# A change to a kernel

A Trainium2 kernel in raw Bass. Each change is traced through the code before it is run; then its result is given, and at the end why.

## The inputs

The reference program's inputs, by name, type and shape:

~~~text
x: float32 [64, 256, 256]
adj: float32 [256, 256]
L0_gnn_W1: float32 [256, 512]
L0_gnn_W2: float32 [512, 1024]
L0_gnn_W3: float32 [1024, 256]
L1_gnn_W1: float32 [256, 128]
L1_gnn_b1: float32 [128]
L1_gnn_W2: float32 [128, 256]
L1_gnn_b2: float32 [256]
~~~

## The kernel

This version passes the check below. Parts that the changes do not touch are left out, as marked.

~~~python
from contextlib import ExitStack
import concourse.bass as bass
from concourse import mybir
F32 = mybir.dt.float32
ALU = mybir.AluOpType
ACT = mybir.ActivationFunctionType
AX = mybir.AxisListType
P = 128
N = 256
NB = N // P
LAST = N - 2
C0 = 16
# ... lines 13 to 25 stand in the diff
SLOTS2 = 8
LEVELS = 4
NEAR = 1e-12
DEFLATE = 0.45 * 8 * 2.0 ** -24 / 2 ** 0.5
def gnn_spectral_kernel(nc, x, adj, g_w1, g_w2, g_w3, s_w1, s_b1, s_w2, s_b2, out):
# ... lines 31 to 40 left out
    with ExitStack() as ctx:
        def sb(name, shape):
            return ctx.enter_context(nc.sbuf_tensor(name, shape, F32))
# ... lines 44 to 50 left out
        cut = sb("cut", [P, KS])
        cut0 = sb("cut0", [P, C0])
        points0 = sb("points0", [P, C0])
        cnt0 = sb("cnt0", [P, C0])
        found0 = sb("found0", [P, NB, 4])
        index = sb("index", [P, NB])
# ... lines 57 to 60 left out
        v2 = sb("v2", [P, F])
        c1 = sb("c1", [P, 1])
        c2 = sb("c2", [P, F])
        mhalf = sb("mhalf", [P, NB])
# ... lines 65 to 71 stand in the diff
        A = sb("A", [P, NB, N])
        tmp = sb("tmp", [P, NB, N])
        QT = sb("QT", [P, NB, N])
        V = sb("V", [P, NB, N])
# ... lines 76 to 91 left out
        root_s = sb("root_s", [P, 2])
        sc = sb("sc", [P, 12])
        Eb = sb("Eb", [P, N])
        Db = sb("Db", [P, N])
# ... lines 96 to 105 stand in the diff
        lo = sb("lo", [P, NB])
        step = sb("step", [P, 1])
        lam = sb("lam", [P, NB])
        ext = sb("ext", [P, 8])
# ... lines 110 to 120 stand in the diff
        early = sb("early", [P, 2 * N])
# ... lines 122 to 132 stand in the diff
        lev = sb("lev", [P, 6, NB, 16])
        sgn = sb("sgn", [P, 4, NB])
        thr = sb("thr", [P, 2])
        T = sb("T", [P, NB, N])
# ... lines 137 to 181 left out
        diag_ready, diag_rows, tri_v, sturm_v, vec_v = sem("diag_ready"), sem("diag_rows"), sem("tri_v"), sem("sturm_v"), sem("vec_v")
# ... lines 183 to 188 left out
        w_ready, ln2_p, bias_rows = sem("w_ready"), sem("ln2_p"), sem("bias_rows")
        unit, evac, x1_ready, x1_saved = sem("unit"), sem("evac"), sem("x1_ready"), sem("x1_saved")
        ln2_v, h2_ready = sem("ln2_v"), sem("h2_ready")
        turned, turned_saved, projected, proj_saved = (
# ... lines 193 to 199 stand in the diff
        def blocks(k0):
# ... lines 201 to 215 stand in the diff
        NU = len(UNITS)
        AT = {n: i for i, n in enumerate(UNITS)}
        SIZE = {"agg": 4, "hid": 4, "agg2": 4, "hid2": 8, "g3": 16, "res": 4}
        PARTS = {"agg": 1, "hid": 1, "agg2": 1, "hid2": 2, "g3": 4, "res": 1}
# ... lines 220 to 234 stand in the diff
            return [i for i, m in slot if m == (2 if UNITS[i][0] == "hid" else SIZE[UNITS[i][0]]) - 1]
        @block.sync
        def _(sp):
            sp.dma_start(adj_sb[:, :, :], adj.rearrange("(b p) n -> p b n", p=P)).then_inc(load_adj, 16)
# ... lines 239 to 242 left out
            sp.dma_start(c2[:, :], s_b2.rearrange("(o n) -> o n", o=1).to_broadcast([P, F])).then_inc(load_w, 16)
            def load(dst, sems, pair):
                for j in range(2):
                    sp.dma_start(dst[:, j, :, :], xrows[bass.ds(2 * pair + j, 1), :, :, :]
                                 .rearrange("o p b f -> p (o b) f")).then_inc(sems[j], 16)
            def save_pair(pair):
                sp.wait_ge(x1_ready, 2 * pair + 3)
                for j in range(2):
                    sp.dma_start(x1rows[bass.ds(2 * pair + j, 1), :, :, :].rearrange("o p b f -> p (o b) f"),
# ... lines 252 to 257 left out
            with sp.Fori(0, PAIRS - 2) as t:
# ... lines 259 to 264 left out
            def load_one(b, slot):
                sp.dma_start(xin[:, slot, :, :], x1rows[bass.ds(b, 1), :, :, :]
                             .rearrange("o p b f -> p (o b) f")).then_inc(load_x1[slot], 16)
            def store_one(b, slot):
                sp.wait_ge(fin_ready, b + 2)
                sp.dma_start(outrows[bass.ds(b, 1), :, :, :].rearrange("o p b f -> p (o b) f"),
# ... lines 271 to 275 left out
            with sp.Fori(0, B // SLOTS2 - 1) as t:
# ... lines 277 to 282 left out
        def _(pool):
# ... lines 284 to 289 left out
            for i, value in enumerate((-1.0 / F, 1.0 / F, LN_EPS, -1.0)):
                pool.memset(coef[:, i, :], value).then_inc(consts, 1)
            for i, first in enumerate(FROM_ONE):
                pool.memset(primer[:, i:i + 1], 0.0).then_inc(first, 1)
            pool.wait_ge(consts, 10)
            pool.affine_select(out=ident[:, :, :], in_=ident[:, :, :], compare_op=ALU.not_equal, fill=1.0, base=0,
                               pattern=[[P, NB], [-1, N]], channel_multiplier=1).then_inc(consts, 1)
            pool.affine_select(out=below[:, :, :], in_=below[:, :, :], compare_op=ALU.is_gt, fill=0.0, base=0,
                               pattern=[[P, NB], [-1, N]], channel_multiplier=1).then_inc(consts, 1)
            pool.iota(cut[:, :], pattern=[[1, KS]], base=1, channel_multiplier=0,
                      allow_small_or_imprecise_dtypes=True).then_inc(consts, 1)
            pool.iota(cut0[:, :], pattern=[[1, C0]], base=1, channel_multiplier=C0,
                      allow_small_or_imprecise_dtypes=True).then_inc(consts, 1)
            pool.iota(index[:, :], pattern=[[P, NB]], base=0, channel_multiplier=1,
                      allow_small_or_imprecise_dtypes=True).then_inc(consts, 1)
            pool.wait_ge(consts, CONSTS)
            def keep_reflector(k, b0):
                pool.wait_ge(v_ready, k + 1)
                pool.tensor_copy(Eb[:, bass.ds(k, 1)], sc[:, 4:5])
                pool.tensor_copy(V[:, b0:NB, bass.ds(k, 1)].squeeze(2), v[:, b0:NB]).then_inc(v_saved, 1)
# ... lines 310 to 326 left out
                pool.wait_ge(load_xr[j], 16 * pair + 16)
                pool.wait_ge(evac, NU * pair + AT["res", j, 0] + 2)
                pool.tensor_tensor(xres[:, j, :, :], xres[:, j, :, :], res[:, j, :, :], ALU.add).then_inc(x1_ready, 1)
# ... lines 330 to 336 stand in the diff
                        if s in LN_AT:
                            ln_minus_mean(t + 1, LN_AT.index(s))
                        if s - 2 in LN_AT:
                            ln_scale(t + 1, LN_AT.index(s - 2))
# ... lines 341 to 346 left out
            for l in range(TREE):
# ... lines 348 to 350 left out
                pool.affine_select(out=first_halves, in_=whole, compare_op=ALU.is_ge, fill=0.0, base=-half,
# ... lines 352 to 354 left out
                pool.affine_select(out=first_halves, in_=first_halves, compare_op=ALU.is_ge, fill=0.0,
                                   base=2 * half - 1, pattern=[[2 * half, P // (2 * half)], [0, half]],
# ... lines 357 to 359 left out
            for l in range(TREE):
                pool.tensor_tensor(crossed[:, l, :, :], gramV[:, :, :],
                                   halves[:, l, :].unsqueeze(1).to_broadcast([P, 2, P]), ALU.mult).then_inc(crossed_s, 1)
            with pool.Fori(WITH_STEPS, PAIRS - 1) as t:
# ... lines 364 to 380 left out
            with pool.Fori(0, PAIRS) as t:
# ... lines 382 to 384 left out
        def _(act):
# ... lines 386 to 418 left out
                    act.wait_ge(x1_ready, 2 * pair + j + 1)
                act.activation(dst.rearrange("p a n -> p (a n)"), ring[i % 4][:, :],
                               ACT.Relu if stage in ("hid", "hid2") else ACT.Copy).then_inc(evac, 1)
# ... lines 422 to 429 stand in the diff
                        step_root(k, columns(k0))
                        for i in completed(work_beside[s - 1][1]) if s else []:
                            evacuate(t, i)
                        for j, at in enumerate(LN_AT):
                            if 0 <= s - at < 6 and (s - at) % 2 == 0:
                                LN[(s - at) // 2](t + 1, j)
                        for i in completed(work_beside[s][0]):
                            evacuate(t, i)
                    for i in completed(work_beside[-1][1]):
# ... lines 439 to 463 left out
            def pair_body(pair, more, joins=False):
                for f, (i, part, parts) in enumerate(FRAGS):
# ... lines 466 to 473 left out
            with act.Fori(WITH_STEPS, FIRST_ROUND) as t:
                pair_body(t, True)
            pair_body(FIRST_ROUND, True, True)
            with act.Fori(FIRST_ROUND + 1, PAIRS - 2) as t:
# ... lines 478 to 507 left out
            with act.Fori(0, B // SLOTS2 - 1) as t:
# ... lines 509 to 513 left out
        def _(dve):
            count = [0]
            def link(ins):
                count[0] += 1
                ins.then_inc(setup_v, 1)
                dve.wait_ge(setup_v, count[0])
# ... lines 520 to 528 left out
            link(dve.tensor_reduce(small[:, 0, :], A[:, :, :], AX.X, ALU.add))
            link(dve.tensor_tensor(tmp[:, :, :], adjT[:, :, :], adj_sb[:, :, :], ALU.add))
            link(dve.tensor_reduce(small[:, 1, :], tmp[:, :, :], AX.X, ALU.add))
            link(dve.tensor_tensor(small[:, 1, :], small[:, 1, :], small[:, 0, :], ALU.subtract))
            dve.tensor_scalar(small[:, 2, :], small[:, 1, :], 1e-30, None, ALU.max).then_inc(deg_ready, 1)
            dve.wait_ge(deg_root, 1)
            link(dve.reciprocal(small[:, 4, :], small[:, 3, :]))
# ... lines 536 to 552 left out
            def householder(k, k0, bl):
                b0, c0 = bl[0], columns(k0)
                def done(i):
                    dve.wait_ge(house_v, HOUSE * k + i + 1)
                def at(ins):
                    ins.then_inc(house_v, 1)
                half, inv_len, h_, beta, inv_h, head, scaled, uq, turn_w = (sc[:, i:i + 1] for i in range(1, 10))
                square, length = root_s[:, 0:1], root_s[:, 1:2]
                here = bass.ds(k + 1, 1)
                alpha = xr[:, here]
                done(0)
                dve.wait_ge(xrow, k + 1)
                at(dve.tensor_copy(xr[:, c0:N], p_x[:, c0:N]))
                done(1)
# ... lines 567 to 569 left out
                at(ins)
                at(dve.tensor_scalar(half, alpha, 0.0, 0.5, ALU.is_ge, ALU.subtract))
                dve.wait_ge(root, k + 1)
                at(dve.reciprocal(inv_len, length))
                done(3)
                at(dve.tensor_tensor(scaled, length, half, ALU.mult))
                at(dve.tensor_tensor(uq, square, half, ALU.mult))
                done(6)
                dve.wait_ge(v_saved, k + 1)
                at(dve.scalar_tensor_tensor(beta, inv_len, uq, scaled, ALU.mult, ALU.add))
                done(7)
                dve.scalar_tensor_tensor(qcol[:, b0:NB], A[:, b0:NB, here].squeeze(2), beta, pc[:, b0:NB],
                                         ALU.mult, ALU.add).then_inc(q_ready, 1)
                dve.scalar_tensor_tensor(v[:, b0:NB], ident[:, b0:NB, here].squeeze(2), beta, xc[:, b0:NB],
                                         ALU.mult, ALU.add).then_inc(v_ready, 1)
                at(dve.tensor_scalar(h_, alpha, beta, beta, ALU.add, ALU.mult))
                at(dve.tensor_scalar(head, alpha, beta, None, ALU.add))
                at(dve.tensor_scalar(alpha, alpha, beta, None, ALU.add))
                done(8)
                at(dve.reciprocal(inv_h, h_))
                done(11)
                dve.wait_ge(v_ready, k + 1)
                at(dve.tensor_scalar(vn[:, b0:NB], v[:, b0:NB], inv_h, -1.0, ALU.mult, ALU.mult))
                dve.wait_ge(q_ready, k + 1)
                at(dve.tensor_scalar(qn[:, b0:NB], qcol[:, b0:NB], inv_h, -1.0, ALU.mult, ALU.mult))
                dve.wait_ge(qrow, k + 1)
                at(dve.scalar_tensor_tensor(prods[:, NB - 1, c0:N], p_q[:, c0:N], 1.0, xr[:, c0:N],
                                            ALU.mult, ALU.mult, accum_out=uq))
                done(13)
                at(dve.scalar_tensor_tensor(col[:, b0:NB], vn[:, b0:NB], p_q[:, here],
                                            A[:, b0:NB, here].squeeze(2), ALU.mult, ALU.add))
                done(14)
                at(dve.tensor_scalar(turn_w, uq, inv_h, inv_h, ALU.mult, ALU.mult))
                done(16)
                at(dve.scalar_tensor_tensor(w[:, b0:NB], v[:, b0:NB], turn_w, qn[:, b0:NB], ALU.mult, ALU.add))
                done(17)
                at(dve.scalar_tensor_tensor(col[:, b0:NB], w[:, b0:NB], head, col[:, b0:NB], ALU.mult, ALU.add))
                done(18)
                dve.tensor_tensor(xc[:, b0:NB], col[:, b0:NB], below[:, b0:NB, here].squeeze(2),
# ... lines 609 to 612 left out
                at(ins)
                done(19)
                for b in bl:
                    ins = dve.scalar_tensor_tensor(A[:, b, c0:N], xr[:, c0:N], w[:, b:b + 1], A[:, b, c0:N],
                                                   ALU.mult, ALU.add)
# ... lines 618 to 624 stand in the diff
            for k in TAIL:
                householder(k, k, range(NB - 1, NB))
            dve.wait_ge(house_v, HOUSE * LAST + 1)
            dve.tensor_tensor(tmp[:, :, :], A[:, :, :], ident[:, :, :], ALU.mult).then_inc(diag_ready, 1)
            dve.wait_ge(diag_rows, 1)
            link(dve.tensor_copy(Db[:, :], p_q[:, 0:N]))
# ... lines 631 to 633 left out
            link(dve.tensor_tensor(ne2[:, :], Eb[:, :], Eb[:, :], ALU.mult))
            link(dve.tensor_scalar(ne2[:, :], ne2[:, :], 1e-30, -1.0, ALU.max, ALU.mult))
# ... lines 636 to 639 left out
            link(dve.tensor_tensor(tmp[:, 0, :], Db[:, :], pad[:, :], ALU.subtract))
            link(dve.tensor_tensor(tmp[:, 1, :], Db[:, :], pad[:, :], ALU.add))
            link(dve.tensor_reduce(ext[:, 0:1], tmp[:, 0, :], AX.X, ALU.min))
            link(dve.tensor_reduce(ext[:, 1:2], tmp[:, 1, :], AX.X, ALU.max))
            link(dve.tensor_tensor(ext[:, 2:3], ext[:, 1:2], ext[:, 0:1], ALU.subtract))
            link(dve.tensor_scalar(ext[:, 3:4], ext[:, 2:3], 5e-4, 1e-6, ALU.mult, ALU.add))
            link(dve.tensor_tensor(ext[:, 4:5], ext[:, 0:1], ext[:, 3:4], ALU.subtract))
# ... lines 647 to 693 stand in the diff
                link(dve.scalar_tensor_tensor(dgs[:, :], gramV[:, a, :], 1.0, ident[:, 0, 0:P], ALU.mult, ALU.mult,
                                              accum_out=dg[:, a:a + 1]))
            link(dve.tensor_scalar(dg[:, 0:2], dg[:, 0:2], 0.5, 1e-36, ALU.mult, ALU.max))
            link(dve.reciprocal(dg[:, 2:4], dg[:, 0:2]))
# ... lines 698 to 702 left out
            for q in range(4):
                for a in range(NB):
                    ins = dve.tensor_scalar(flat(tmp), ps[q][:, :], index[:, a:a + 1], None, ALU.is_le, ALU.add,
                                            accum_out=found0[:, a, q:q + 1])
                    link(ins)
# ... lines 708 to 735 stand in the diff
            dve.wait_ge(t_saved, JOINS)
            lam_all = lam[:, :].unsqueeze(1).to_broadcast([P, N, NB])
# ... lines 738 to 769 stand in the diff
            link(dve.tensor_reduce(gmin[:, :], gam[:, :, :].rearrange("p i a -> p a i"), AX.X, ALU.min))
            for b in range(NB):
                link(dve.tensor_scalar(hot[:, b, :], gam[:, :, b], gmin[:, b:b + 1], None, ALU.is_equal))
            link(dve.tensor_scalar(pad[:, :], Eb[:, :], -1.0, None, ALU.mult))
            link(dve.memset(mul_up[:, :, :], 0.0))
            link(dve.memset(mul_dn[:, :, :], 0.0))
            for b in range(NB):
                link(dve.tensor_tensor(mul_up[:, b, 0:N - 1], Rfb[:, 0:N - 1, b], pad[:, 0:N - 1], ALU.mult))
                link(dve.tensor_tensor(mul_dn[:, b, 1:N], Rfb[:, 0:N - 1, NB + b][:, ::-1], pad[:, 0:N - 1], ALU.mult))
            for b in range(NB):
                link(dve.tensor_tensor_scan(up[:, b, ::-1], mul_up[:, b, ::-1], hot[:, b, ::-1], 0.0, ALU.mult, ALU.add))
                link(dve.tensor_tensor_scan(dn[:, b, :], mul_dn[:, b, :], hot[:, b, :], 0.0, ALU.mult, ALU.add))
            link(dve.tensor_tensor(Z[:, :, :], up[:, :, :], dn[:, :, :], ALU.add))
            link(dve.tensor_tensor(Z[:, :, :], Z[:, :, :], hot[:, :, :], ALU.subtract))
            link(dve.tensor_tensor(Zsq[:, :, :], Z[:, :, :], Z[:, :, :], ALU.mult))
            dve.tensor_reduce(nrm[:, 0, :], Zsq[:, :, :], AX.X, ALU.add).then_inc(z_root_in, 1)
            dve.wait_ge(z_root, 1)
            link(dve.reciprocal(nrm[:, 2, :], nrm[:, 1, :]))
# ... lines 788 to 790 left out
            for b in range(NB):
                link(dve.tensor_tensor(T[:, b, :], ident[:, b, :], Db[:, :], ALU.mult))
# ... lines 793 to 798 left out
            for b in range(NB):
                link(dve.tensor_scalar(delta[:, b, :], lamrow[:, :], lam[:, b:b + 1], None, ALU.subtract))
            link(dve.tensor_tensor(tmp[:, :, :], delta[:, :, :], delta[:, :, :], ALU.mult))
            link(dve.tensor_scalar(tmp[:, :, :], tmp[:, :, :], NEAR, None, ALU.add))
            link(dve.reciprocal(winv[:, :, :], tmp[:, :, :]))
# ... lines 804 to 807 left out
            for n in range(REFINE):
                dve.wait_ge(gram, 2 * n + 1)
                link(dve.tensor_copy(flat(up), ps[2][:, :]))
                dve.tensor_tensor(flat(R), flat(ident), ps[1][:, :], ALU.subtract).then_inc(tz_ready, 1)
# ... lines 812 to 825 left out
            for level in range(LEVELS, -1, -1):
                nodes = 2 ** level
                size = N // nodes
                mass = lev[:, 0, :, 0:nodes]
                link(dve.tensor_reduce(mass, Zsq[:, :, :].rearrange("p a (m s) -> p a m s", s=size), AX.X, ALU.add))
                link(dve.tensor_reduce(sgn[:, 0, :], mass, AX.X, ALU.max))
                link(dve.tensor_tensor(mass, mass, sgn[:, 0, :].unsqueeze(2).to_broadcast([P, NB, nodes]),
                                       ALU.is_equal))
                t1, t2 = lev[:, 1, :, 0:nodes], lev[:, 2, :, 0:nodes]
                if level == LEVELS:
                    link(dve.tensor_tensor(t1, Z[:, :, 0:N:size], mass, ALU.mult))
                    link(dve.tensor_reduce(sgn[:, 1, :], t1, AX.X, ALU.add))
# ... lines 838 to 840 left out
                m = size // 2
                link(dve.tensor_tensor(t1, Z[:, :, m - 1:N:size], Eabs[:, m - 1:N:size].unsqueeze(1)
                                       .to_broadcast([P, NB, nodes]), ALU.mult))
                link(dve.tensor_tensor(t2, Z[:, :, m:N:size], Eb[:, m - 1:N:size].unsqueeze(1)
                                       .to_broadcast([P, NB, nodes]), ALU.mult))
                link(dve.tensor_tensor(t1, t1, t2, ALU.add))
                link(dve.tensor_tensor(t1, t1, mass, ALU.mult))
                link(dve.tensor_reduce(sgn[:, 1, :], t1, AX.X, ALU.add))
                link(dve.tensor_scalar(sgn[:, 2, :], sgn[:, 1, :], 0.0, 2.0, ALU.is_lt, ALU.mult))
# ... lines 850 to 852 left out
                link(dve.tensor_tensor(sgn[:, 2, :], sgn[:, 2, :], sgn[:, 3, :], ALU.subtract))
# ... lines 854 to 867 left out
            link(dve.tensor_reduce(usum[:, :], U[:, :, :], AX.X, ALU.add))
            for b in range(NB):
                link(dve.tensor_scalar(shift[:, b, :], c2[:, :], usum[:, b:b + 1], None, ALU.mult))
            def statistics(j, slot, turn):
                dve.wait_ge(load_x1[slot], 16 * turn + 16)
# ... lines 873 to 881 left out
            def save_spec(pair, j):
                dve.wait_ge(spectral, 2 * pair + j + 1)
                dve.tensor_tensor(spec[:, j, :, :],
                                  p2[j][1][:, NB * HS:2 * NB * HS].rearrange("p (a d) -> p a d", a=NB),
                                  floor.unsqueeze(1).to_broadcast([P, NB, HS]), ALU.max).then_inc(spec_saved, 1)
# ... lines 887 to 893 left out
            def body(pair, q, more, turn):
# ... lines 895 to 898 left out
                if more:
                    after = (q + 2) % (SLOTS2 // 2)
                    dve.wait_ge(ln2_v, 4 * NB * (pair + 2))
                    for j in range(2):
                        statistics(j, 2 * after + j, turn + (q + 2) // (SLOTS2 // 2))
# ... lines 904 to 923 left out
            with dve.Fori(0, B // SLOTS2 - 1) as t:
# ... lines 925 to 929 left out
        def _(pe):
# ... lines 931 to 937 left out
            def row(dst, col, bl):
                for b in bl:
                    ins = pe.transpose(dst[:, P * b:P * b + P], col(b).to_broadcast([P, P]), ident[:, 0, 0:P])
# ... lines 941 to 943 left out
            def group(dst, terms):
                return [(dst, a, b, n == 0, n == len(terms) - 1) for n, (a, b) in enumerate(terms)]
            def unit_matmuls(i):
# ... lines 947 to 949 left out
                if stage == "agg":
                    return sum([group(half[f], [(h[:, j, b, P * f:P * f + P], weightT[:, b, :]) for b in range(NB)])
# ... lines 952 to 954 left out
                if stage == "agg2":
                    return sum([group(half[c], [(hid[:, j, b, P * (2 * q + c):P * (2 * q + c) + P], weightT[:, b, :])
                                                for b in range(NB)]) for c in range(2)], [])
                if stage == "hid2":
                    return sum([group(half[c], [(w2[:, d, P * (2 * q + c):P * (2 * q + c) + P], agg2T[:, j, d, :])
                                                for d in range(H1B)]) for c in range(2)], [])
                if stage == "g3":
                    return sum([group(half[m], [(hid2T[:, j, d, P * m:P * m + P], w3[:, d, :]) for d in range(H2B)])
                                for m in range(NB)], [])
                return sum([group(half[m], [(weightT[:, b, P * m:P * m + P], g3[:, j, b, :]) for b in range(NB)])
                            for m in range(NB)], [])
            BEFORE = {"hid": "agg", "agg2": "hid", "hid2": "agg2", "g3": "hid2", "res": "g3"}
            def unit_waits(pair, i):
                stage, j, _ = UNITS[i]
# ... lines 969 to 971 left out
                else:
                    need = max(n for n, (st, jj, _) in enumerate(UNITS) if st == BEFORE[stage] and jj == j)
                    pe.wait_ge(evac, NU * pair + max(need, i - 4) + 2)
            def work(pair, i, first, last):
                if first == 0:
                    unit_waits(pair, i)
                mms = unit_matmuls(i)
                for dst, a, b, start, stop in mms[first:last]:
                    ins = pe.matmul(dst, a, b, start=start, stop=stop)
                if last == len(mms):
# ... lines 982 to 988 left out
                row(p_x, lambda b: xc[:, b:b + 1], bl).then_inc(xrow, 1)
            def step_q(k, bl):
                pe.wait_ge(q_ready, k + 1)
# ... lines 992 to 1000 stand in the diff
                        step_x(k, bl)
                        for i, m in work_beside[s][0]:
                            work(t, i, m, m + 1)
                        step_q(k, bl)
                        for i, m in work_beside[s][1]:
# ... lines 1006 to 1012 left out
            pe.matmul(p_x[:, 5:6], A[:, NB - 1, N - 2:N - 1].to_broadcast([P, P]), ident[:, NB - 1, N - 1:N],
# ... lines 1014 to 1019 left out
            for n, (b, a) in enumerate(((0, 0), (1, 0), (1, 1))):
                ins = pe.transpose(ps[2][:, P * n:P * n + P], V[:, b, P * a:P * a + P], ident[:, 0, 0:P])
            ins.then_inc(gram_v, 1)
            with pe.Fori(WITH_STEPS, FIRST_ROUND) as t:
# ... lines 1024 to 1026 left out
            for c in range(C0):
                ins = pe.transpose(ps[c // 4][:, P * (c % 4):P * (c % 4) + P], cnt0[:, c:c + 1].to_broadcast([P, P]),
# ... lines 1029 to 1051 left out
            def first_rows(_):
                pe.wait_ge(t_saved, 2 * TREE)
                pe.matmul(ps[0][:, 0:N], Tt[:, 0, 0, :], VT[:, 0:2, :].rearrange("p a n -> p (a n)"), start=True, stop=True).then_inc(t_made, 1)
            def first_applied(_):
# ... lines 1056 to 1060 left out
            def second_rows(_):
                pe.wait_ge(t_saved, 2 * TREE + 2)
                pe.matmul(ps[0][:, 0:N], V[:, 1, P:2 * P], QT[:, 1, :], start=True, stop=True).then_inc(t_made, 1)
            def second_solved(_):
                pe.wait_ge(t_saved, 2 * TREE + 3)
                pe.matmul(ps[0][:, N:2 * N], Tt[:, 0, 1, :], M2[:, :], start=True, stop=True).then_inc(t_made, 1)
            def second_applied(_):
# ... lines 1068 to 1072 left out
            for f in range(len(FRAGS)):
# ... lines 1074 to 1076 left out
                fragment(FIRST_ROUND, f)
            with pe.Fori(FIRST_ROUND + 1, PAIRS - 2) as t:
# ... lines 1079 to 1100 left out
            def ztz(n):
                pe.wait_ge(tz_ready, n + 1)
                product(ps[0], Zt, up).then_inc(gram, 1)
# ... lines 1104 to 1107 left out
            def eigenvectors(_):
# ... lines 1109 to 1111 left out
                pe.matmul(ps[3][:, N:2 * N], c1[:, 0:1].to_broadcast([P, P]), v2[:, :], start=True, stop=True)
                pe.transpose(ps[3][:, 0:P], c1[:, 0:1].to_broadcast([P, P]), ident[:, 0, 0:P]).then_inc(bias_rows, 1)
# ... lines 1114 to 1116 left out
            BETWEEN = dict(zip(range(REFINE_AT, 2 * len(FRAGS), REFINE_EVERY), between))
# ... lines 1118 to 1136 left out
            def second(pair, s, more):
                for j in range(2):
                    pe.wait_ge(turned_saved, 2 * pair + j + 1)
                    run(sum([group(p2[j][1][:, HS * r:HS * r + HS],
                                   [(h2T[:, j, f, P * r:P * r + P], v1[:, f, :]) for f in range(FB)])
                             for r in range(NB)], [])).then_inc(projected, 1)
                for j in range(2):
                    pe.wait_ge(proj_saved, 2 * pair + j + 1)
                    run(sum([group(p2[j][1][:, HS * (NB + m):HS * (NB + m) + HS],
# ... lines 1146 to 1153 left out
                for j in range(2):
                    pe.wait_ge(back_saved, 2 * pair + j + 1)
                    pe.wait_ge(fin_ready, 2 * pair + 1)
                    run(sum([group(p2[j][3][:, F * m:F * m + F], [(backT[:, j, P * m:P * m + P], v2[:, :])])
# ... lines 1158 to 1160 left out
            with pe.Fori(0, PAIRS // 2 - 1) as t:
# ... lines 1162 to 1167 left out
def kernel(**inputs):
# ... lines 1169 to 1174 left out
    for name in _INS:
        a = _np.ascontiguousarray(inputs[name])
        arrays[f"in_{name}_dram"] = a
        args.append(nc.dram_tensor(f"in_{name}_dram", a.shape, _mybir.dt.from_np(a.dtype), kind="ExternalInput").ap())
    for i, (shape, dtype) in enumerate(_OUTS):
        dt = _mybir.dt.from_np(_np.dtype(dtype))
        args.append(nc.dram_tensor(f"out_{i}_dram", shape, dt, kind="ExternalOutput").ap())
# ... lines 1182 to 1184 left out
~~~

## The check

Each version is built for the chip and then run in the instruction-level simulator with its race detector on. The run must end, and the outputs must be finite and agree with the reference within bounds. A version can fail by a data race, a semaphore race, a deadlock, NaN or inf, wrong values, a read of memory that it has not written, or a refusal by the build. The simulator fills memory that was never written with NaN and refuses most reads of bytes that still belong to an earlier tile.

## Change 1, to the kernel above

~~~diff
--- before.py
+++ after.py
@@ -13,13 +13,10 @@
 KS = 20
 ROUNDS = 2
 REFINE = 2
-UNROLL = 15
+ROUNDS_OF = 16
+TWO_WAY = P // ROUNDS_OF
 LN_EPS = 1e-5
 HOUSE = 20
-TURN = 4 * UNROLL + 4
-STURM0 = TURN * ((N - 1) // UNROLL) + 5
-STURM = STURM0 + 4
-VTURN = 3 * UNROLL + 4
 CONSTS = 15
 TREE = 7
 JOINS = 2 * TREE + 5
@@ -65,7 +62,6 @@
         coef = sb("coef", [P, 4, NB])
         tiny = sb("tiny", [P, 1])
         pad = sb("pad", [P, N])
-        guard = sb("guard", [P, 2 * NB])
         adj_sb = sb("adj_sb", [P, NB, N])
         adjT = sb("adjT", [P, NB, N])
         weightT = sb("weightT", [P, NB, N])
@@ -96,10 +92,9 @@
         ne2 = sb("ne2", [P, N])
         Eabs = sb("Eabs", [P, N])
         points = sb("points", [P, NB, KS])
-        piv = sb("piv", [P, UNROLL + 1, NB * KS])
-        negs = sb("negs", [P, UNROLL, NB * KS])
-        nec = sb("nec", [P, UNROLL])
-        pinv = sb("pinv", [P, NB * KS])
+        negs = sb("negs", [P, ROUNDS_OF * 2 * NB * KS])
+        pinv = sb("pinv", [P, 2, NB * KS])
+        meet = sb("meet", [P, 3, NB * KS])
         cnt = sb("cnt", [P, NB * KS])
         below_j = sb("below_j", [P, NB, KS])
         found = sb("found", [P, NB])
@@ -110,11 +105,8 @@
         before_y = sb("before_y", [P, 2 * N])
         Y = before_y[:, :].rearrange("p (n b) -> p n b", b=NB)
         Gn, Rn = before_y[:, 0:N].rearrange("p (a n) -> p a n", a=2), before_y[:, N:2 * N]
-        qc = sb("qc", [P, UNROLL + 1, 2 * NB])
-        rc = sb("rc", [P, UNROLL, 2 * NB])
-        nefc = sb("nefc", [P, UNROLL, 2 * NB])
         shared = sb("shared", [P, 12 * N])
-        NEfb, Qfb, Rfb = (shared[:, 4 * N * i:4 * N * i + 4 * N].rearrange("p (n c) -> p n c", c=2 * NB) for i in range(3))
+        Qfb, Rfb = (shared[:, 4 * N * i:4 * N * i + 4 * N].rearrange("p (n c) -> p n c", c=2 * NB) for i in range(2))
         crossed = shared[:, 0:TREE * N].rearrange("p (l a n) -> p l a n", l=TREE, a=2)
         VT = shared[:, TREE * N + TREE * P:12 * N].rearrange("p (a n) -> p a n", a=3)
         halves = shared[:, TREE * N:TREE * N + TREE * P].rearrange("p (l n) -> p l n", l=TREE)
@@ -122,11 +114,9 @@
         gam = early[:, :].rearrange("p (n b) -> p n b", b=NB)
         M2, Xn = early[:, 0:N], early[:, N:2 * N]
         gmin = sb("gmin", [P, NB])
-        hot = sb("hot", [P, NB, N])
-        mul_up = sb("mul_up", [P, NB, N])
-        mul_dn = sb("mul_dn", [P, NB, N])
-        up = sb("up", [P, NB, N])
-        dn = sb("dn", [P, NB, N])
+        ahead = sb("ahead", [P, 5 * NB * N])
+        hot, mul_up, mul_dn, up, dn = (ahead[:, NB * N * i:NB * N * (i + 1)].rearrange("p (b n) -> p b n", b=NB)
+                                       for i in range(5))
         Z = sb("Z", [P, NB, N])
         Zsq = sb("Zsq", [P, NB, N])
         nrm = sb("nrm", [P, 6, NB])
@@ -193,7 +183,7 @@
             sem("turned"), sem("turned_saved"), sem("projected"), sem("proj_saved"))
         spectral, spec_saved, back, back_saved = sem("spectral"), sem("spec_saved"), sem("back"), sem("back_saved")
         s_out, fin_ready, shifted, stored = sem("s_out"), sem("fin_ready"), sem("shifted"), sem("stored")
-        LN_AT = (2, 8)
+        LN_AT = (1, 5)
         FROM_ONE = (v_saved, house_v, sturm_v, vec_v, evac, x1_ready, fin_ready)
         primer = sb("primer", [P, len(FROM_ONE)])
         block = ctx.enter_context(nc.Block())
@@ -201,15 +191,14 @@
             return range(1 if k0 + 1 >= P else 0, NB)
         def columns(k0):
             return max(k0, P) if k0 + 1 >= P else k0
-        WIDE, LONG, NARROW = (7, 4), (7, 3), (5, 3)
-        GROUPS = [(0, 2, 14, WIDE), (2, 4, 14, WIDE), (4, 6, 14, WIDE), (6, 8, 14, WIDE), (8, 9, 15, LONG),
-                  (9, 11, 18, NARROW), (11, 13, 18, NARROW), (13, 16, 18, NARROW)]
+        GROUPS = [(0, 3, 10, 0.64), (3, 7, 11, 0.64), (7, 10, 12, 0.64), (10, 11, 12, 0.64), (11, 12, 13, 0.64),
+                  (12, 19, 13, 0.62), (19, 21, 14, 0.62)]
         WITH_STEPS = GROUPS[-1][1]
         FIRST_STEP = [sum((b - a) * n for a, b, n, _ in GROUPS[:g]) for g in range(len(GROUPS))]
         TAIL = range(FIRST_STEP[-1] + (GROUPS[-1][1] - GROUPS[-1][0]) * GROUPS[-1][2], LAST)
         PAIRS = B // 2
         REFINE_AT, REFINE_EVERY, TURN_AT, VECTORS_AT = 14, 4, 56, 60
-        FIRST_ROUND = WITH_STEPS + 4
+        FIRST_ROUND = WITH_STEPS + 2
         UNITS = [(s, j, q) for s, parts in
                  (("agg", 1), ("hid", NB), ("agg2", H1B // 2), ("hid2", H2B // 2), ("g3", 1), ("res", 1))
                  for j in range(2) for q in range(parts)]
@@ -220,15 +209,13 @@
         FRAGS = [(i, p, PARTS[st]) for i, (st, _, _) in enumerate(UNITS) for p in range(PARTS[st])]
         WORK = [(i, m, SIZE[st] // (2 if st == "hid" else SIZE[st])) for i, (st, _, _) in enumerate(UNITS)
                 for m in range(2 if st == "hid" else SIZE[st])]
-        def beside(steps, slots):
-            filled = [[[] for _ in slots] for _ in range(steps)]
-            at_slot, room = 0, slots[0]
+        def beside(steps, share):
+            filled = [([], []) for _ in range(steps)]
+            total, done = sum(size for _, _, size in WORK), 0
             for i, m, size in WORK:
-                while room <= 0:
-                    at_slot += 1
-                    room += slots[at_slot % len(slots)]
-                filled[at_slot // len(slots)][at_slot % len(slots)].append((i, m))
-                room -= size
+                step, place = divmod(done * steps / total, 1)
+                filled[int(step)][int(place >= share)].append((i, m))
+                done += size
             return filled
         REFLECTORS_AT = 10
         def completed(slot):
@@ -330,7 +317,7 @@
             for j in range(2):
                 ln_minus_mean(0, j)
                 ln_scale(0, j)
-            for (first, last, steps, slots), k0 in zip(GROUPS, FIRST_STEP):
+            for (first, last, steps, share), k0 in zip(GROUPS, FIRST_STEP):
                 with pool.Fori(first, last) as t:
                     for s in range(steps):
                         keep_reflector(steps * t + (k0 - steps * first) + s, blocks(k0)[0])
@@ -422,8 +409,8 @@
             for j in range(2):
                 for part in LN:
                     part(0, j)
-            for (first, last, steps, slots), k0 in zip(GROUPS, FIRST_STEP):
-                work_beside = beside(steps, slots)
+            for (first, last, steps, share), k0 in zip(GROUPS, FIRST_STEP):
+                work_beside = beside(steps, share)
                 with act.Fori(first, last) as t:
                     for s in range(steps):
                         k = steps * t + (k0 - steps * first) + s
@@ -618,7 +605,7 @@
                 at(ins)
             dve.wait_ge(house_v, 1)
             dve.tensor_tensor(xc[:, :], A[:, :, 0], below[:, :, 0], ALU.mult).then_inc(col_ready, 1)
-            for (first, last, steps, slots), k0 in zip(GROUPS, FIRST_STEP):
+            for (first, last, steps, share), k0 in zip(GROUPS, FIRST_STEP):
                 with dve.Fori(first, last) as t:
                     for s in range(steps):
                         householder(steps * t + (k0 - steps * first) + s, k0, blocks(k0))
@@ -647,47 +634,63 @@
             for b in range(NB):
                 link(dve.tensor_copy(lo[:, b:b + 1], ext[:, 4:5]))
             link(dve.scalar_tensor_tensor(step[:, :], ext[:, 3:4], 2.0, ext[:, 2:3], ALU.mult, ALU.add))
-            def sturm_counts(base, pts, chains, width):
-                W = chains * width
+            sturm = [1]
+            def sturm_counts(pts, W):
+                size = ROUNDS_OF * 2 * W
+                piv = [ahead[:, size * i:size * i + size].rearrange("p (c d w) -> p c d w", c=ROUNDS_OF, d=2)
+                       for i in range(2)]
+                signs = negs[:, 0:size].rearrange("p (c d w) -> p c d w", c=ROUNDS_OF, d=2)
                 def at(ins):
                     ins.then_inc(sturm_v, 1)
-                dve.wait_ge(sturm_v, base)
-                at(dve.tensor_scalar(piv[:, UNROLL, 0:W], pts, Db[:, 0:1], -1.0, ALU.subtract, ALU.mult))
-                at(dve.memset(negs[:, :, 0:W], 0.0))
-                dve.wait_ge(sturm_v, base + 2)
-                at(dve.tensor_scalar(negs[:, 0, 0:W], piv[:, UNROLL, 0:W], 0.0, None, ALU.is_lt))
-                with dve.Fori(0, (N - 1) // UNROLL) as g:
-                    turn = base + 3 + TURN * g
-                    dve.wait_ge(sturm_v, turn)
-                    at(dve.tensor_scalar(nec[:, :], ne2[:, bass.ds(g * UNROLL, UNROLL)], 1.0, None, ALU.mult))
-                    at(dve.tensor_copy(piv[:, 0, 0:W], piv[:, UNROLL, 0:W]))
-                    dve.wait_ge(sturm_v, turn + 2)
-                    at(dve.tensor_tensor(piv[:, 1:UNROLL + 1, 0:W],
-                                         Db[:, bass.ds(g * UNROLL + 1, UNROLL)].unsqueeze(2)
-                                         .to_broadcast([P, UNROLL, W]),
-                                         pts.unsqueeze(1).to_broadcast([P, UNROLL, W]), ALU.subtract))
-                    for c in range(UNROLL):
-                        for a in range(chains):
-                            lane = slice(a * width, a * width + width)
-                            dve.wait_ge(sturm_v, turn + 3 + (4 * c - chains + a + 1 if c else 0))
-                            ins = dve.reciprocal(pinv[:, lane], piv[:, c, lane])
-                            ins.then_inc(sturm_v, 2 // chains)
-                        for a in range(chains):
-                            lane = slice(a * width, a * width + width)
-                            dve.wait_ge(sturm_v, turn + 3 + 4 * c + (a + 1) * 2 // chains)
-                            ins = dve.scalar_tensor_tensor(piv[:, c + 1, lane], pinv[:, lane], nec[:, c:c + 1],
-                                                           piv[:, c + 1, lane], ALU.mult, ALU.add)
-                            ins.then_inc(sturm_v, 2 // chains)
-                    dve.wait_ge(sturm_v, turn + TURN - 1)
-                    at(dve.scalar_tensor_tensor(negs[:, :, 0:W], piv[:, 1:UNROLL + 1, 0:W], 0.0, negs[:, :, 0:W],
-                                                ALU.is_lt, ALU.add))
-                dve.wait_ge(sturm_v, base + STURM0 - 2)
-                at(dve.tensor_reduce(cnt[:, 0:W], negs[:, :, 0:W].rearrange("p i c -> p c i"), AX.X, ALU.add))
+                    sturm[0] += 1
+                    return sturm[0]
+                def minus_points(g):
+                    i, n = ROUNDS_OF * g, ROUNDS_OF if g < TWO_WAY else 1
+                    for d, diag in ((0, Db[:, i:i + n]), (1, Db[:, N - n - i:N - i][:, ::-1])):
+                        ins = dve.tensor_tensor(piv[g % 2][:, 0:n, d, :],
+                                                diag.unsqueeze(2).to_broadcast([P, n, W]),
+                                                pts.unsqueeze(1).to_broadcast([P, n, W]), ALU.subtract)
+                        made = at(ins)
+                    return made
+                dve.wait_ge(sturm_v, sturm[0])
+                at(dve.memset(signs, 0.0))
+                ready = minus_points(0)
+                pivot_made, counted = [ready, ready], ready
+                for g in range(TWO_WAY):
+                    for c in range(ROUNDS_OF):
+                        if c == 2:
+                            dve.wait_ge(sturm_v, counted)
+                            minus_points(g + 1)
+                        i = ROUNDS_OF * g + c
+                        here = piv[g % 2][:, c, :, :]
+                        there = piv[g % 2][:, c + 1, :, :] if c + 1 < ROUNDS_OF else piv[(g + 1) % 2][:, 0, :, :]
+                        inverse_made = [0, 0]
+                        for d in range(2):
+                            dve.wait_ge(sturm_v, pivot_made[d])
+                            inverse_made[d] = at(dve.reciprocal(pinv[:, d, 0:W], here[:, d, :]))
+                        for d, off in ((0, i), (1, N - 2 - i)):
+                            dve.wait_ge(sturm_v, inverse_made[d])
+                            pivot_made[d] = at(dve.scalar_tensor_tensor(
+                                there[:, d, :], pinv[:, d, 0:W], ne2[:, off:off + 1], there[:, d, :],
+                                ALU.mult, ALU.add))
+                    counted = at(dve.scalar_tensor_tensor(signs, piv[g % 2], 0.0, signs, ALU.is_lt, ALU.add))
+                down, up_ = piv[TWO_WAY % 2][:, 0, 0, :], piv[(TWO_WAY - 1) % 2][:, ROUNDS_OF - 1, 1, :]
+                dve.wait_ge(sturm_v, sturm[0])
+                at(dve.tensor_tensor(meet[:, 0, 0:W], down, up_, ALU.add))
+                dve.wait_ge(sturm_v, sturm[0])
+                at(dve.tensor_scalar(meet[:, 1, 0:W], pts, Db[:, P:P + 1], -1.0, ALU.subtract, ALU.mult))
+                at(dve.tensor_reduce(cnt[:, 0:W], signs.rearrange("p c d w -> p w (c d)"), AX.X, ALU.add))
+                dve.wait_ge(sturm_v, sturm[0])
+                at(dve.scalar_tensor_tensor(meet[:, 2, 0:W], up_, 0.0, cnt[:, 0:W], ALU.is_lt, ALU.subtract))
+                at(dve.tensor_tensor(meet[:, 1, 0:W], meet[:, 0, 0:W], meet[:, 1, 0:W], ALU.is_lt))
+                dve.wait_ge(sturm_v, sturm[0])
+                at(dve.tensor_tensor(cnt[:, 0:W], meet[:, 1, 0:W], meet[:, 2, 0:W], ALU.subtract))
+                dve.wait_ge(sturm_v, sturm[0])
             link(dve.tensor_scalar(step[:, :], step[:, :], 1.0 / (P * C0 + 1), None, ALU.mult))
             dve.scalar_tensor_tensor(points0[:, :], cut0[:, :], step[:, 0:1], ext[:, 4:5].to_broadcast([P, C0]),
                                      ALU.mult, ALU.add).then_inc(sturm_v, 1)
-            sturm_counts(2, points0[:, :], 1, C0)
-            dve.wait_ge(sturm_v, STURM0 + 1)
+            sturm[0] += 1
+            sturm_counts(points0[:, :], C0)
             dve.tensor_copy(cnt0[:, :], cnt[:, 0:C0]).then_inc(cnt_ready, 1)
             dve.wait_ge(gram_saved, 1)
             for a in range(2):
@@ -708,28 +711,16 @@
             dve.tensor_reduce(found[:, :], found0[:, :, :], AX.X, ALU.add).then_inc(found_ready, 1)
             dve.wait_ge(found_ready, 1)
             link(dve.scalar_tensor_tensor(lo[:, :], found[:, :], step[:, 0:1], lo[:, :], ALU.mult, ALU.add))
-            with dve.Fori(0, ROUNDS) as r:
-                base = r * STURM + STURM0 + 1
-                def done(i):
-                    dve.wait_ge(sturm_v, base + i)
-                def at(ins):
-                    ins.then_inc(sturm_v, 1)
-                done(0)
-                dve.tensor_scalar(step[:, :], step[:, :], 1.0 / (KS + 1), None, ALU.mult).then_inc(sturm_v, 1)
-                done(1)
-                at(dve.scalar_tensor_tensor(points[:, :, :], cut[:, :].unsqueeze(1).to_broadcast([P, NB, KS]),
-                                            step[:, 0:1], lo[:, :].unsqueeze(2).to_broadcast([P, NB, KS]),
-                                            ALU.mult, ALU.add))
-                sturm_counts(base + 2, points[:, :, :].rearrange("p a c -> p (a c)"), NB, KS)
-                M = STURM0 + 1
-                done(M)
-                at(dve.tensor_tensor(below_j[:, :, :], cnt[:, 0:NB * KS].rearrange("p (a c) -> p a c", a=NB),
-                                     index[:, :].unsqueeze(2).to_broadcast([P, NB, KS]), ALU.is_le))
-                done(M + 1)
-                at(dve.tensor_reduce(found[:, :], below_j[:, :, :], AX.X, ALU.add))
-                done(M + 2)
-                at(dve.scalar_tensor_tensor(lo[:, :], found[:, :], step[:, 0:1], lo[:, :], ALU.mult, ALU.add))
-            dve.wait_ge(sturm_v, STURM * ROUNDS + STURM0 + 1)
+            for r in range(ROUNDS):
+                link(dve.tensor_scalar(step[:, :], step[:, :], 1.0 / (KS + 1), None, ALU.mult))
+                link(dve.scalar_tensor_tensor(points[:, :, :], cut[:, :].unsqueeze(1).to_broadcast([P, NB, KS]),
+                                              step[:, 0:1], lo[:, :].unsqueeze(2).to_broadcast([P, NB, KS]),
+                                              ALU.mult, ALU.add))
+                sturm_counts(points[:, :, :].rearrange("p a c -> p (a c)"), NB * KS)
+                link(dve.tensor_tensor(below_j[:, :, :], cnt[:, :].rearrange("p (a c) -> p a c", a=NB),
+                                       index[:, :].unsqueeze(2).to_broadcast([P, NB, KS]), ALU.is_le))
+                link(dve.tensor_reduce(found[:, :], below_j[:, :, :], AX.X, ALU.add))
+                link(dve.scalar_tensor_tensor(lo[:, :], found[:, :], step[:, 0:1], lo[:, :], ALU.mult, ALU.add))
             dve.scalar_tensor_tensor(lam[:, :], step[:, 0:1].to_broadcast([P, NB]), 0.5, lo[:, :],
                                      ALU.mult, ALU.add).then_inc(lam_ready, 1)
             dve.wait_ge(lam_ready, 1)
@@ -738,32 +729,26 @@
             link(dve.tensor_tensor(Y[:, :, :], Db[:, :].unsqueeze(2).to_broadcast([P, N, NB]), lam_all, ALU.subtract))
             link(dve.tensor_copy(Qfb[:, :, 0:NB], Y[:, :, :]))
             link(dve.tensor_copy(Qfb[:, :, NB:2 * NB], Y[:, ::-1, :]))
-            link(dve.tensor_copy(NEfb[:, 0:N - 1, 0:NB], ne2[:, 0:N - 1].unsqueeze(2).to_broadcast([P, N - 1, NB])))
-            link(dve.tensor_copy(NEfb[:, 0:N - 1, NB:2 * NB],
-                                 ne2[:, 0:N - 1][:, ::-1].unsqueeze(2).to_broadcast([P, N - 1, NB])))
-            with dve.Fori(0, (N - 1) // UNROLL) as g:
-                turn = VTURN * g + 1
-                dve.wait_ge(vec_v, turn)
-                dve.tensor_scalar(qc[:, :, :], Qfb[:, bass.ds(g * UNROLL, UNROLL + 1), :], 1.0, None,
-                                  ALU.mult).then_inc(vec_v, 1)
-                dve.tensor_scalar(nefc[:, :, :], NEfb[:, bass.ds(g * UNROLL, UNROLL), :], 1.0, None,
-                                  ALU.mult).then_inc(vec_v, 1)
-                for c in range(UNROLL):
-                    def done(j):
-                        dve.wait_ge(vec_v, turn + 2 + 3 * c + j)
-                    done(0)
-                    dve.reciprocal(rc[:, c, :], qc[:, c, :]).then_inc(vec_v, 1)
-                    done(1)
-                    dve.scalar_tensor_tensor(guard[:, :], rc[:, c, :], 1e20, nefc[:, c, :],
-                                             ALU.min, ALU.mult).then_inc(vec_v, 1)
-                    done(2)
-                    dve.tensor_tensor(qc[:, c + 1, :], qc[:, c + 1, :], guard[:, :], ALU.add).then_inc(vec_v, 1)
-                dve.wait_ge(vec_v, turn + VTURN - 2)
-                dve.tensor_scalar(Qfb[:, bass.ds(g * UNROLL + 1, UNROLL), :], qc[:, 1:UNROLL + 1, :], 1.0, None,
-                                  ALU.mult).then_inc(vec_v, 1)
-                dve.tensor_scalar(Rfb[:, bass.ds(g * UNROLL, UNROLL), :], rc[:, :, :], 1e20, None,
-                                  ALU.min).then_inc(vec_v, 1)
-            dve.wait_ge(vec_v, VTURN * ((N - 1) // UNROLL) + 1)
+            chains = [slice(0, NB), slice(NB, 2 * NB)]
+            for i in range(N - 1):
+                for d, lane in enumerate(chains):
+                    if i:
+                        dve.wait_ge(vec_v, 4 * i - 1 + d)
+                    dve.reciprocal(Rfb[:, i, lane], Qfb[:, i, lane]).then_inc(vec_v, 1)
+                for d, (lane, off) in enumerate(zip(chains, (i, N - 2 - i))):
+                    dve.wait_ge(vec_v, 4 * i + 2 + d)
+                    dve.scalar_tensor_tensor(Qfb[:, i + 1, lane], Rfb[:, i, lane], ne2[:, off:off + 1],
+                                             Qfb[:, i + 1, lane], ALU.mult, ALU.add).then_inc(vec_v, 1)
+            dve.wait_ge(vec_v, 4 * (N - 1) + 1)
+            RF, QF = Rfb[:, 0:N - 1, :], Qfb[:, 1:N, :]
+            link(dve.tensor_scalar(RF, RF, 1e20, None, ALU.min))
+            for lane, offs, diag in ((chains[0], ne2[:, 0:N - 1], Y[:, :, :]),
+                                     (chains[1], ne2[:, 0:N - 1][:, ::-1], Y[:, ::-1, :])):
+                link(dve.tensor_tensor(QF[:, :, lane], RF[:, :, lane],
+                                       offs.unsqueeze(2).to_broadcast([P, N - 1, NB]), ALU.mult))
+                link(dve.tensor_tensor(QF[:, :, lane], QF[:, :, lane], diag[:, 1:N, :], ALU.add))
+            link(dve.reciprocal(RF, Qfb[:, 0:N - 1, :]))
+            link(dve.tensor_scalar(RF, RF, 1e20, None, ALU.min))
             link(dve.tensor_tensor(gam[:, :, :], Qfb[:, :, 0:NB], Y[:, :, :], ALU.subtract))
             link(dve.tensor_tensor(gam[:, :, :], gam[:, :, :], Qfb[:, ::-1, NB:2 * NB], ALU.add))
             link(dve.tensor_tensor(gam[:, :, :], gam[:, :, :], gam[:, :, :], ALU.mult))
@@ -992,9 +977,9 @@
                 row(p_q, lambda b: qcol[:, b:b + 1], bl).then_inc(qrow, 1)
             pe.wait_ge(load_w, 16 * 7)
             pe.wait_ge(w_ready, 1)
-            for (first, last, steps, slots), k0 in zip(GROUPS, FIRST_STEP):
+            for (first, last, steps, share), k0 in zip(GROUPS, FIRST_STEP):
                 bl = blocks(k0)
-                work_beside = beside(steps, slots)
+                work_beside = beside(steps, share)
                 with pe.Fori(first, last) as t:
                     for s in range(steps):
                         k = steps * t + (k0 - steps * first) + s
~~~

### Trace

1. The hunks in the diff's order.
 - Constants: `UNROLL`, `TURN`, `STURM*` and `VTURN` go; `ROUNDS_OF = 16` and `TWO_WAY = 8` come.
 - Buffers: `guard`, `piv`, `nec`, `qc`, `rc`, `nefc` go; `negs` becomes 1280 floats, `pinv` becomes [2, 40], `meet` is new. `Qfb, Rfb` move to 0:4N and 4N:8N of `shared`. `hot, mul_up, mul_dn, up, dn` become views of `ahead`.
 - Schedule: `LN_AT`, `GROUPS`, `FIRST_ROUND` and `beside` change, with their loops on Pool, Act, DVE and PE.
 - `sturm_counts` is rewritten as an unrolled two-ended recurrence on `sturm_v`; the ROUNDS loop is unrolled.
 - The eigenvector recurrence is unrolled on `vec_v`, with clamping moved after it.

2. Steps in `GROUPS`: 3·10=30, 4·11=44, 3·12=36, 12, 13, 7·13=91, 2·14=28. The starts are 0, 30, 74, 110, 122, 135, 226 and the total is 254 = `LAST`. `TAIL` is therefore `range(254, 254)`, empty. Is a reflector lost? No: k runs 0 to 253, and `HOUSE * LAST + 1` still counts all of them. `blocks(122)` keeps both blocks and `blocks(135)` keeps block 1, which suits rows above 135.

3. `beside`: can PE wait on an evacuation that Act will only do after PE leaves the same slot? SIZE gives H1B=4 and H2B=8, and 22 units of total size 2·4+4·4+4·4+8·8+2·16+2·4=144. With 10 steps a step holds 14.4, the second slot about 5.2. Except in the last step of a trip, Act evacuates slot 1 of s after `step_root` of s+1, so a dependence inside one such slot 1 would hang.
 The closest pair is agg j0, last piece at 3, and hid j0, first at 8. With 10 steps slot 1 of step 0 starts at 9.2; with 14 steps it covers 6.4 to 10.3 and holds 8 but not 3. The `i - 4` ring puts three units, at least 12, between the two pieces. No slot 1 spans that. The index `int(step)` stays below `steps`, since `done < total`.

4. `LN_AT = (1, 5)`: Act's parts fall at s=1,3,5 and 5,7,9, all inside the shortest group of 10 steps. The agg matmuls of pair t (sizes 0 to 7) lie in step 0 even with 14 steps, before s=1. The bodies of the LN parts are left out.

5. Sturm buffers. With W=40, `size` is 16·2·40=1280; two make 2560, exactly `ahead` (5·2·256). With W=16 each is 512. `hot`, `mul_up`, `mul_dn`, `up` and `dn` are first written in the printed code after these rounds. Other users among left-out lines are not known.

6. Sturm semaphore. Pool's primer sets `sturm_v` to 1, `points0` makes 2, and `sturm[0] += 1` agrees. In the first call memset makes 3 and `minus_points(0)` makes 4 and 5; `pivot_made=[5, 5]`. At c=0 the reciprocals make 6 and 7, the fused ops wait 6 and 7 and make 8 and 9. At c=1 the reciprocals wait 8 and 9. These waits name the exact producer.

7. Sturm reuse. At g, c=2, `minus_points(g + 1)` overwrites the buffer that the sign count of g-1 read; is that read over? `dve.wait_ge(sturm_v, counted)` comes first and closes it. The same wait orders `signs` before its next update. The sign count at the end of g reads rows 0 to 15, the last written at c=14 and waited for by the reciprocals of c=15. At g=7 `minus_points(8)` writes one row, `Db[128]` and `Db[127]`, and c=15 updates it.

8. Sturm arithmetic. `down` is row 128 from the top; `up_` is buffer 1, row 15, d=1, which is matrix row 255-127=128 from below. The counted signs cover 0..127 and 255..128. The end computes cnt - [up_<0] + [down+up_ < Db[128]-x], the correct count with row 128 joined. Each pass over `meet` is separated by `wait_ge(sturm_v, sturm[0])` where it reads an earlier result. The two ops sharing a group do not touch each other's outputs. This closes.

9. `shared`: Qfb at 0:4N and Rfb at 4N:8N overlie `crossed` and part of `halves`. They are first written after `dve.wait_ge(t_saved, JOINS)`, and the old views overlay the same region. Rfb columns 0 to 254 are all written before they are read.

10. The eigenvector chain. `vec_v` is in `FROM_ONE`, so it starts at 1. At i=0 the reciprocals make 2 and 3; the fused ops wait `4 * i + 2 + d` = 2 and 3, which matches, and make 4 (d=0) and 5 (d=1). In general the fused ops of i-1 make 4i and 4i+1.

11. Does the next reciprocal wait for its input? The line is `dve.wait_ge(vec_v, 4 * i - 1 + d)`. At i=1 that is 3 for d=0 and 4 for d=1. Value 3 is the second reciprocal of i=0, already waited for by the fused op of d=1. So `dve.reciprocal(Rfb[:, 1, 0:NB], Qfb[:, 1, 0:NB])` may start while the fused op that writes `Qfb[:, 1, 0:NB]`, which makes 4, is in flight. For d=1 the wait is satisfied by the d=0 fused op, while its operand comes from the one that makes 5.
 A middle trip, i=100: the producers make 400 and 401, the waits are 399 and 400. The last trip, i=254: producers 1016 and 1017, waits 1015 and 1016.

12. Is the base perhaps different? The final wait `4 * (N - 1) + 1` = 1021 equals the last fused op's value, 4·254+5, under a start of 1. The inverse waits also fit only that start: from 0, i=0 with d=1 would wait 3 when only the two reciprocals and one fused op could come, and that fused op is enough to make 3, but d=0 would wait 2 for both reciprocals and the final 1021 would never be met by 1020 increments. So the start is 1 and the reciprocal waits are one short.
 The removed two-chain Sturm code had `4 * c - chains + a + 1` above a base of `turn + 3`, which names the producer exactly.

13. Does queue order cover it? The Trainium skill's VectorE page ("VectorE: DVE Perf Modes") says that DRAIN does not make a same-engine read-after-write safe. One intervening DVE op was measured to remove the stale read on silicon, and here one op does stand between the pair. That is a measurement of timing, not a semaphore order; no printed wait orders these two accesses.

14. Later passes: the clamp on `RF`, the products into `QF`, and the second reciprocal all go through `link`, each complete before the next. Y supplies the diagonal again, and both reversed views match `Qfb`'s initial copies.

15. Ranking: the missing order at i=1 is met on every schedule, in all 254 later trips and both chains, as a read of `Qfb` not ordered after its write. The values may come out right, but the race detector should report it. No earlier fault was found; the left-out LN and Pool lines carry the remaining doubt. The forecast is a data race.

Verdict before the run: it fails with a data race (chance of passing: 6 in 100).

### Result

The version failed with a data race.

~~~text
RaceCondition: Single-core race (core 0)
READ(shared) without proper synchronization with prior op WRITE(shared) which is DVE instruction #7965, but this READ is only synchronized with DVE instructions through #7964.
Prior Instruction I-13912 : DVE TensorScalarPtr wait:S[vec_v]>=2 out=[dt.float32@shared_set+4:[[3072, 128], [1, 2]]] in=[dt.float32@shared_set+1024:[[3072, 128], [1, 2]], dt.float32@ne2_set:[[256, 128], [1, 1]], dt.float32@shared_set+4:[[3072, 128], [1, 2]]] op0=AluOpType.mult reverse0=False op1=AluOpType.add reverse1=False apply_transpose=False is_tensor_scalar_addr=False is_scalar_tensor_tensor=True is_tensor_tensor_scan=False negate_second_output=False  update:S[vec_v]++1
Current Instruction I-13916 : DVE Reciprocal wait:S[vec_v]>=3 out=[dt.float32@shared_set+1028:[[3072, 128], [1, 2]]] in=[dt.float32@shared_set+4:[[3072, 128], [1, 2]]]  update:S[vec_v]++1
~~~

## Trying a fix

Step 11 found this fault: I-13912 is the i = 0, d = 0 fused op that makes `vec_v` 4, and I-13916 is the i = 1 reciprocal that waits only for 3. A repair must supply 4 * i + d, the producer's own value.

~~~diff
--- before.py
+++ after.py
@@ -734,5 +734,5 @@
                 for d, lane in enumerate(chains):
                     if i:
-                        dve.wait_ge(vec_v, 4 * i - 1 + d)
+                        dve.wait_ge(vec_v, 4 * i + d)
                     dve.reciprocal(Rfb[:, i, lane], Qfb[:, i, lane]).then_inc(vec_v, 1)
                 for d, (lane, off) in enumerate(zip(chains, (i, N - 2 - i))):
~~~

With a start of 1, the fused ops of trip i - 1 make 4 * i and 4 * i + 1, which are now the two waits. Both values come from operations already issued, so no deadlock arises, and the fused waits and the final 1021 stay as they are. The Sturm waits recount correctly. What remains is a fault hidden behind this one, in the clamping passes or in the moved `FIRST_ROUND` schedule with its left-out lines; a pass is likely. Chance of passing: 88 in 100.

The patched version passed the check.

The run confirms the one-line repair: the patched version passes, so no second fault hid behind the first as far as the check sees; it was not run on a chip. The patch cures the fault, since each reciprocal now waits for the value that its own operand's producer makes. It adds no order beyond that dependence and keeps both chains interleaved and the whole change in place. The try said that a repair must supply exactly `4 * i + d`. That is too strict: 4 * i + 1 for both chains would also have ordered the reads, though the first reciprocal would then also wait for the other chain.

## Why change 1 failed

The rule that decides the case comes from the message: queue order on the vector engine does not order a read after a write. Before the change the eigenvector loop ran one chain, and `done(0)`, `done(1)` and `done(2)` each waited for the increment just before, so every operand's producer was counted. The Trainium skill's VectorE page measured that one intervening DVE op removes the stale read, and one op stands between here. Harm on a chip is therefore unproven.

The trace in hindsight. The forecast was right, by the true cause. Steps 11 and 12 decided it: step 11 set the waits beside the producers, and step 12 fixed the start at 1, since 1 plus 255·4 is 1021. The closest pair of step 3 is only tied: g3 j1, last piece at 135, and res j1, first at 140, stand as near and went unchecked; no slot 1 holds both. Steps 4 and 5 left open the unseen LN bodies and other users of `ahead`; the patched version, which differs from the failing one only in the wait, settles those doubts for the check. It likewise carries the two-ended Sturm count of steps 5 to 8 and the schedule of steps 2 and 3.

To carry over. When operations on the vector engine are ordered by a counted semaphore and a loop over them is unrolled or split into chains, number every increment from the semaphore's starting value. Check that each operation, by its own wait or an earlier one on the engine, waits for at least the value that the last of its operands' producers, and of the earlier users of what it overwrites, makes, and for no value that only a later operation could supply. Begin with the first trip that carries a dependence.
